# A change to a kernel

A Trainium2 kernel in Tile for eight cores. Each change is traced through the code before it is run; then its result is given, and at the end why.

## The inputs

From the reference program:

~~~python
kernel_name = 'mk_seq_postln_d2_jaxref_r8_b4c302'
~~~

The reference program's inputs, by name, type and shape, before any split over the cores:

~~~text
L0_attn_x: bfloat16 [2, 512, 512]
L0_attn_Wqkv: bfloat16 [512, 384]
L0_attn_bqkv: bfloat16 [384]
L0_attn_Wo: bfloat16 [128, 512]
L0_attn_bo: bfloat16 [512]
L0_ffn_ln_w: bfloat16 [512]
L0_ffn_gate_w: bfloat16 [1792, 512]
L0_ffn_up_w: bfloat16 [1792, 512]
L0_ffn_down_w: bfloat16 [512, 1792]
L1_attn_w_qkv: bfloat16 [768, 512]
L1_attn_b_qkv: bfloat16 [768]
L1_attn_w_o: bfloat16 [512, 512]
L1_attn_b_o: bfloat16 [512]
L1_ffn_gate_w: bfloat16 [513, 3]
L1_ffn_gate_b: bfloat16 [3]
L1_ffn_w1: bfloat16 [3, 512, 512]
L1_ffn_b1: bfloat16 [3, 512]
L1_ffn_w2: bfloat16 [3, 512, 512]
L1_ffn_b2: bfloat16 [3, 512]
~~~

## The kernel

This version passes the check below.

~~~python
import random
import numpy as np
import concourse.bass as bass
from concourse import mybir
from concourse.libnrt import PhysicalAddress, get_dma_mask_from_physical, logical_to_physical_core_id
from concourse.masks import make_identity
BF = mybir.dt.bfloat16
F32 = mybir.dt.float32
A = mybir.AluOpType
ACT = mybir.ActivationFunctionType
AX = mybir.AxisListType.X
EPS = 1e-5
GROUPS = [list(range(8))]
C_COS, C_SIN, C_TXT, C_VIS, C_EPS, C_MASK, C_TGT, C_W = 0, 16, 32, 33, 34, 36, 76, 85
def input_shard_spec():
    return {"L0_attn_x": ("core_a", None, None)}
def routes(arm):
    first = arm.logical - arm.logical % 8
    phys = [logical_to_physical_core_id(first + r, arm.node_id_4, trn_type="TRN2") for r in range(8)]
    masks = [get_dma_mask_from_physical(p, phys[0]) for p in phys]
    pa = PhysicalAddress.from_phys(phys[0])
    count = [sum(bin(m).count("1") for m in masks[max(1, 4 * h):4 * h + 4]) for h in range(2)]
    return dict(pid=pa.pnc, routing_id=pa.rid, dma_engine_mask=masks[arm.logical % 8]), count
def core_table():
    t = np.zeros((8, 128, C_W), dtype=np.float32)
    inv = 1.0 / 10000.0 ** (np.arange(0, 16, 2, dtype=np.float32) / 16.0)
    nv = int(512 * 0.3)
    for c in range(8):
        pos = (c % 4) * 128 + np.arange(128, dtype=np.float32)
        ang = (pos[:, None] * inv[None, :]).astype(np.float32)
        t[c, :, C_COS:C_COS + 16] = np.repeat(np.cos(ang), 2, axis=1)
        s = np.sin(ang)
        t[c, :, C_SIN:C_SIN + 16] = np.stack([-s, s], axis=-1).reshape(128, 16)
        t[c, :, C_TXT] = (pos >= nv) / (float(512 - nv) * 512.0)
        t[c, :, C_VIS] = (pos < nv) / (float(nv) * 512.0)
        t[c, :, C_TGT:C_TGT + 9] = [0, 1, 2, 0, 1, 2, 1, 1, 0.5]
        t[c, :, C_EPS + 1] = 1e-8 / 512
        for r in range(8):
            for f in range(5):
                t[c, :, C_MASK + 8 * f + r] = float(r // 4 == c // 4 if f < 2 else r == 4 * (c // 4))
    return t
UNITS = [(0, 0), (0, 2), (0, 3), (0, 1), (1, 1), (1, 3), (1, 0), (1, 2)]
WEIGHTS = dict(k=1.54, S=2.31, m=-0.11, q=1.92, qe=1.55, T=0.88, pv=6.08, n=99, w=0.09, seed=4236, amp=0.2)
LAT = 0.18
def attention_order(units, W):
    ops = {}
    def op(name, eng, dur, deps=(), alloc=None, frees=None, key=0.0):
        ops[name] = dict(eng=eng, dur=dur, deps=list(deps), alloc=alloc, frees=frees, key=key)
    c = 1 / 1950.0
    need = {(0, 0): (0,), (0, 1): (0, 1), (1, 0): (2,), (1, 1): (2,)}
    for b in range(2):
        u0 = min(u for u, (bb, _) in enumerate(units) if bb == b)
        op(("prepk", b), "DP"[b], (0.2, 0.6)[b], key=-99 + b)
        op(("prep", b), "DP"[b], (0.14, 0.34)[b], [("prepk", b)], key=-98 + b)
        op(("prepm", b), "P", 0.34, key=-99 + 2 * b)
        op(("q0", b), "T", 512 * c, [("prep", b)], alloc="mm", key=u0 - W["k"] + 0.01)
        for t in range(2 - b):
            op(("k", b, t), "T", 512 * c, [("prepk", b)], alloc="mm", key=u0 - W["k"] - 0.02 + 0.01 * t)
        ku = u0 - W["k"]
        for x, cols in ((0, 128), (1, 384)) if b == 0 else ((2, 512),):
            dur = (0.052 + 0.00083 * cols, 0.065 + 0.00052 * cols)
            for j in range(4 if b == 0 else 1):
                t = j // 2
                e = "AD" if x == 1 else "DA"[t] if b == 0 else "A"
                op(("ke", b, j, x), e, dur if x == 1 else dur["AD".index(e)],
                   [("k", b, t)] + [("ke", 0, 2 * t + h, 0) for h in range(2) if x == 1], frees=("k", b, t),
                   key=ku - 0.02 + 0.01 * j + 0.2 * x)
            e = "AD" if x == 1 else "DA"[b]
            op(("qm", b, x), e, dur if x == 1 else dur["AD".index(e)], [("q0", b)] + [("qm", 0, 0)] * (x == 1),
               frees=("q0", b), key=ku + 0.2 * x)
        op(("qn", b), "D", 0.24, [("qm", b, 1 + b)], key=ku + 0.25)
        if b:
            for j in range(4):
                op(("kp", j), "P", 0.6, [("ke", 1, 0, 2)], key=ku + 0.2 + 0.1 * j)
    for u, (b, i) in enumerate(units):
        np_ = 2 if i >= 2 else 1
        n = (i + 1) * 128
        scols = {0: 512, 1: 1024, 2: 768, 3: 1024}[i]
        mdur = {0: 0.6, 1: 1.13, 2: 0.865, 3: 1.13}[i]
        for p in range(np_):
            op(("S", u, p), "T", scols * c, [("qm", b, x) for x in need[b, i > 0]] + ([("qn", b)] if i else []) + [
                ("kp", j) if b else ("ke", b, j, x) for j in range(4 * p // np_, 4 * (p + 1) // np_) for x in need[b, i > 0]], alloc="S",
               key=u - W["S"] + 0.5 * p)
            op(("max", u, p), "D", mdur, [("S", u, p)], frees=("S", u, p), key=u + 0.5 * p - W["m"])
        op(("qt", u), "T", 128 * c, [("prepm", b)] + [("max", u, p) for p in range(np_)], alloc="mm", key=u - W["q"])
        op(("qe", u), "A", 0.158, [("qt", u)], frees=("qt", u), key=u - W["qe"])
        per = {0: 4, 1: 2}.get(i, 1)
        for j in range(0, 4, per):
            w = per * n
            op(("T", u, j), "T", w * c, [("qe", u)], alloc="mm", key=u + 0.2 * j - W["T"])
            op(("exp", u, j), "A", 0.052 + 0.00083 * w, [("T", u, j)], frees=("T", u, j), key=u + 0.2 * j)
        for g in range(0, 4, max(per, 2)):
            gs = max(per, 2)
            op(("aff", u, g), "P", 0.579 if gs == 4 else 0.351, [("exp", u, j) for j in range(g, g + gs, per)],
               key=u + 0.2 * g)
            op(("pv", u, g), "T", gs * (i + 1) * 0.026, [("aff", u, g)], key=u + W["pv"] + 0.2 * g)
    for b in range(2):
        last = [("pv", u, g) for u, (bb, i) in enumerate(units) if bb == b for g in range(0, 4, 4 if i == 0 else 2)]
        op(("norm", b), "D", 0.75, last, key=99 if b else W["n"])
    rng = random.Random(W["seed"])
    for o in ops.values():
        o["key"] += W["amp"] * rng.gauss(0, 1)
    bufs = {"mm": 3, "S": 2}
    allocs = {t: [] for t in bufs}
    free_t = {e: 0.0 for e in "TDAP"}
    done, freed, left, order = {}, {}, {}, []
    todo = dict(ops)
    while todo:
        best = None
        for nme, o in todo.items():
            if any(d not in done for d in o["deps"]):
                continue
            if o["alloc"]:
                al = allocs[o["alloc"]]
                k = len(al) - bufs[o["alloc"]]
                if k >= 0 and al[k] not in freed:
                    continue
                fr = freed[al[k]] + 0.1 if k >= 0 else 0.0
            else:
                fr = 0.0
            for e in o["eng"]:
                dur = o["dur"] if not isinstance(o["dur"], tuple) else o["dur"]["AD".index(e)]
                t = max([free_t[e], fr] + [done[d][0] + (0 if done[d][1] == e else LAT) for d in o["deps"]])
                end = t + dur
                rank = (max(t, free_t[e]) + W["w"] * o["key"], end)
                if best is None or rank < best[0]:
                    best = (rank, nme, e, t, end)
        assert best is not None, list(todo)[:5]
        _, nme, e, t, end = best
        o = todo.pop(nme)
        done[nme] = (end, e)
        free_t[e] = end
        if o["alloc"]:
            allocs[o["alloc"]].append(nme)
        if o["frees"]:
            left[o["frees"]] = left.get(o["frees"], sum(p["frees"] == o["frees"] for p in ops.values())) - 1
            if left[o["frees"]] == 0:
                freed[o["frees"]] = end
        order.append((t, nme, e))
    order.sort(key=lambda x: x[0])
    return order, max(v[0] for v in done.values())
def kernel(tc, ins, outs):
    nc = tc.nc
    out = outs[0]
    PE, DVE, SC, GP = nc.tensor, nc.vector, nc.scalar, nc.gpsimd
    table = nc.inline_tensor(core_table().reshape(8 * 128, C_W), name="core_table")
    ET = mybir.EngineType
    with tc.tile_pool(name="sb", bufs=1) as sb, \
            tc.tile_pool(name="wk", bufs=2) as wk, \
            tc.tile_pool(name="ps", bufs=1, space=bass.MemoryType.PSUM) as ps, \
            tc.manual_schedule(engines={ET.PE, ET.DVE, ET.Activation, ET.Pool}):
        def mm2(shape=(128, 512), dt=F32, name="mm"):
            return ps.tile(list(shape), dt, name=name, tag="mm", bufs=3)
        def big(shape=(128, 2, 512), dt=F32, name="big"):
            return ps.tile(list(shape), dt, name=name, tag="big", bufs=2)
        def acc1(shape=(128, 512), dt=F32, name="acc1"):
            return ps.tile(list(shape), dt, name=name, tag="acc1", bufs=1)
        junk = sb.tile([128, 512], BF, name="junk")
        nc.vector.memset(junk[:], 0.0)
        tok0 = (nc.vector.partition_id() % 4) * 128
        idn = sb.tile([128, 128], BF, name="idn")
        make_identity(nc, idn[:])
        def warm(n, dst, cols, rhs=None):
            for _ in range(n):
                PE.matmul(dst, junk[:, 0:128], junk[:, 0:cols] if rhs is None else rhs, start=True, stop=True)
        x = ins["L0_attn_x"]
        xT = sb.tile([128, 4, 512], BF, name="xT")
        xoT = sb.tile([128, 4, 128], BF, name="xoT")
        wqk0 = sb.tile([128, 4, 384], BF, name="wqk0")
        wo0 = sb.tile([128, 512], BF, name="wo0")
        cst = sb.tile([128, C_W], F32, name="cst")
        rows = sb.tile([1, 1792], BF, name="rows")
        R_BO0, R_BQKV1, R_BO1 = 0, 512, 1280
        rows2 = sb.tile([128, 1536], BF, name="rows2")
        DVE.memset(rows2[:], 0.0)
        ones = sb.tile([128, 128], BF, name="ones")
        DVE.memset(ones[:], 1.0)
        b1c = sb.tile([4, 3, 128], BF, name="b1c")
        colsrc = sb.tile([4, 128], BF, name="colsrc")
        lnsrc = sb.tile([4, 128], BF, name="lnsrc")
        dmy = sb.tile([128, 1], F32, name="dmy")
        nhalf = sb.tile([128, 2], F32, name="nhalf")
        DVE.memset(nhalf[:], -0.5)
        gw = sb.tile([128, 4, 3], BF, name="gw")
        grow = sb.tile([1, 8], BF, name="grow")
        nc.sync.dma_start_transpose(out=xT[:], in_=x[0])
        for c0, c1 in ((0, 384),):
            nc.scalar.dma_start(out=wqk0[:, :, c0:c1],
                                in_=ins["L0_attn_Wqkv"][:, c0:c1].rearrange("(k p) f -> p k f", p=128))
        GP.dma_start(out=colsrc[0:3, :], in_=ins["L0_attn_bqkv"].rearrange("(a p) -> a p", p=128))
        GP.dma_start(out=lnsrc[:], in_=ins["L0_ffn_ln_w"].rearrange("(a p) -> a p", p=128))
        nc.scalar.dma_start(out=wo0[:], in_=ins["L0_attn_Wo"][:, :])
        SC.activation(dmy[:], nhalf[:, 0:1], ACT.Exp)
        GP.dma_start(out=rows[:, R_BO0:R_BO0 + 512], in_=ins["L0_attn_bo"].rearrange("(a f) -> a f", a=1))
        GP.dma_start(out=rows[:, R_BQKV1:R_BQKV1 + 768], in_=ins["L1_attn_b_qkv"].rearrange("(a f) -> a f", a=1))
        GP.dma_start(out=rows[:, R_BO1:R_BO1 + 512], in_=ins["L1_attn_b_o"].rearrange("(a f) -> a f", a=1))
        GP.dma_start(out=cst[:], in_=table[bass.ds(nc.gpsimd.partition_id() * 128, 128), :])
        NG = [(0, 896), (896, 896)]
        ND = [(0, 1024), (1024, 512), (1536, 256)]
        gT, uT, dT = [], [], []
        for g, (o, n) in enumerate(NG):
            t = sb.tile([128, 4, n], BF, name=f"gT{g}")
            nc.sync.dma_start_transpose(out=t[:], in_=ins["L0_ffn_gate_w"][o:o + n, :])
            gT.append(t)
            t = sb.tile([128, 4, n], BF, name=f"uT{g}")
            nc.sync.dma_start_transpose(out=t[:], in_=ins["L0_ffn_up_w"][o:o + n, :])
            uT.append(t)
        for g, (o, n) in enumerate(ND):
            t = sb.tile([128, n // 128, 512], BF, name=f"dT{g}")
            nc.sync.dma_start_transpose(out=t[:], in_=ins["L0_ffn_down_w"][:, o:o + n])
            dT.append(t)
        wqkv1 = sb.tile([128, 4, 768], BF, name="wqkv1")
        nc.sync.dma_start_transpose(out=wqkv1[:], in_=ins["L1_attn_w_qkv"][:, :])
        nc.sync.dma_start(out=b1c[:], in_=ins["L1_ffn_b1"].rearrange("e (t f) -> t e f", f=128))
        nc.sync.dma_start(out=rows2[0:1, :], in_=ins["L1_ffn_b2"].rearrange("e f -> (e f)").rearrange("(a f) -> a f", a=1))
        nc.sync.dma_start(out=gw[:], in_=ins["L1_ffn_gate_w"][0:512, :].rearrange("(k p) e -> p k e", p=128))
        nc.sync.dma_start(out=grow[:, 0:3], in_=ins["L1_ffn_gate_w"][512:513, :])
        nc.sync.dma_start(out=grow[:, 3:6], in_=ins["L1_ffn_gate_b"].rearrange("(a f) -> a f", a=1))
        wo1 = sb.tile([128, 4, 512], BF, name="wo1")
        ones1 = sb.tile([1, 128], BF, name="ones1")
        DVE.memset(ones1[:], 1.0)
        onesf = sb.tile([128, 128], F32, name="onesf")
        DVE.memset(onesf[:], 1.0)
        row0f = sb.tile([128, 128], F32, name="row0f")
        DVE.memset(row0f[:], 0.0)
        DVE.memset(row0f[0:1, :], 1.0)
        EPS2 = EPS * EPS / (1.0 + EPS)
        sts = [sb.tile([128, 15], F32, name=f"st{k}") for k in range(4)]
        for k in range(4):
            DVE.memset(sts[k][:, 12:14], 0.0)
            DVE.memset(sts[k][:, 14:15], 512.0 * (EPS if k else EPS2))
        rm = sb.tile([128, 1], F32, name="rm")
        DVE.memset(rm[:], 0.0)
        for j in range(4):
            DVE.memset(rm[32 * j:32 * j + 17, :], 1.0)
        BW = 98
        snd = sb.tile([128, 8, BW], BF, name="snd")
        rcv = sb.tile([128, 8, BW], BF, name="rcv")
        qm = sb.tile([128, 8, 4, 32], BF, name="qm")
        GP.memset(qm[:], 0.0)
        zk = [sb.tile([128, 4, 64], BF, name="zk0"), sb.tile([128, 4, 128], BF, name="zk1")]
        qA = sb.tile([128, 8, 4, 32], BF, name="qA")
        GP.memset(qA[:], 0.0)
        mA = sb.tile([128, 4, 15], BF, name="mA")
        mB = sb.tile([128, 4, 32], BF, name="mB")
        GP.memset(mA[:], 0.0)
        GP.memset(mB[:], 0.0)
        def steps(t, compare, o, fill):
            GP.affine_select(out=t, in_=t, pattern=[[45, 4], [3, 15]], compare_op=compare, fill=fill,
                             base=o, channel_multiplier=-1)
        steps(mB[:, :, 17:32], A.is_gt, 3, -2.0 ** 84)
        for o in range(3):
            steps(mA[:], A.not_equal, o, 2.0 ** (42 - 42 * o))
            steps(mB[:, :, 17:32], A.not_equal, o, -2.0 ** (42 * o - 58))
        GP.tensor_copy(qA[:, :, :, 17:32], mA[:].unsqueeze(1).to_broadcast([128, 8, 4, 15]))
        mBT = sb.tile([128, 128], BF, name="mBT")
        KB = [sb.tile([128, 4, 512], BF, name=f"KB{b}") for b in range(2)]
        kd = sb.tile([128, 512], BF, name="kd")
        GP.memset(snd[:, :, 80:81], 1.0)
        GP.memset(snd[:, :, 97:98], 1.0)
        ecst = sb.tile([128, 4], F32, name="ecst")
        GP.memset(ecst[:], float(np.e))
        Lp = sb.tile([128, 8], F32, name="Lp")
        GP.memset(Lp[:], -1e30)
        L1 = sb.tile([128, 8], F32, name="L1")
        GP.memset(L1[:], -1e30)
        gs = sb.tile([128, 8], F32, name="gs")
        GP.memset(gs[:], 0.0)
        cstb = sb.tile([128, 32], BF, name="cstb")
        og = [sb.tile([128, 4, 256], BF, name=f"og{i}") for i in range(4)]
        ind = sb.tile([4, 4, 128], BF, name="ind")
        def layernorm_stats(ys, n, k):
            st = sts[k]
            for h in range(2):
                DVE.bn_stats(st[:, 6 * h:6 * h + 6], ys[h])
            mv = wk.tile([128, 4], F32, name=f"mv{k}", tag="mv")
            DVE.bn_aggr(mv[:, 0:2], st[:])
            rs = wk.tile([128, 4], F32, name=f"rs{k}", tag="rs")
            DVE.tensor_scalar(mv[:, 2:3], mv[:, 0:1], -1.0, None, A.mult)
            if n > 1:
                DVE.tensor_scalar(mv[:, 3:4], mv[:, 1:2], EPS - EPS2, None, A.add)
                GP.tensor_tensor(rs[:, 1:2], mv[:, 1:2], nhalf[:, 0:1], A.pow)
                GP.tensor_tensor(rs[:, 3:4], rs[:, 1:2], mv[:, 2:3], A.mult)
            v_ = 3 if n > 1 else 1
            GP.tensor_tensor(rs[:, 0:1], mv[:, v_:v_ + 1], nhalf[:, 0:1], A.pow)
            GP.tensor_tensor(rs[:, 2:3], rs[:, 0:1], mv[:, 2:3], A.mult)
            return mv, rs
        def normalize(dst, ys, mv, rs, c_):
            SC.activation(dst[:, 256:512], ys[1], ACT.Identity, scale=rs[:, c_:c_ + 1], bias=rs[:, 2 + c_:3 + c_])
            DVE.tensor_scalar(dst[:, 0:256], ys[0], mv[:, 0:1], rs[:, c_:c_ + 1], A.subtract, A.mult)
        def transpose4(src, dst, k, scale=None, last=None):
            for h in range(2):
                tp = mm2((128, 2, 128), BF, name=f"tp{k}{h}") if h == 0 or last is None else last
                for c in range(2):
                    PE.transpose(tp[:, c, :], src[:, (2 * h + c) * 128:(2 * h + c + 1) * 128], idn[:])
                if scale is None:
                    (SC.copy if h else DVE.tensor_copy)(dst[:, 2 * h:2 * h + 2, :], tp[:])
                    continue
                for c in range(2 * h, 2 * h + 2):
                    if h == 0:
                        DVE.tensor_scalar(dst[:, c, :], tp[:, c, :], scale[:, c:c + 1], None, A.mult)
                    else:
                        SC.activation(dst[:, c, :], tp[:, c - 2, :], ACT.Identity, scale=scale[:, c:c + 1])
        H = [slice(0, 256), slice(256, 512)]
        jt = big(name="jt")[:, 0, :]
        warm(10, jt, 512)
        colp = mm2((128, 8), BF, name="colp")
        PE.transpose(colp[:, 0:3], colsrc[0:3, :], idn[0:3, 0:3])
        col = sb.tile([128, 8], F32, name="col")
        sc0 = 1.0 / float(np.sqrt(128.0))
        DVE.tensor_copy(xoT[:], xT[:, :, bass.ds(tok0, 128)])
        DVE.tensor_copy(col[:, 1:3], colp[:, 1:3])
        DVE.tensor_scalar(col[:, 0:1], colp[:, 0:1], sc0, None, A.mult)
        bvb = sb.tile([128, 128], BF, name="bvb")
        KS = [slice(0, 256), slice(256, 384), slice(384, 512)]
        kTp = [mm2((128, k.stop - k.start), F32, name=f"kTp{k.start}") for k in KS]
        kT = sb.tile([128, 512], BF, name="kT")
        def kmm(h):
            for c in range(4):
                PE.matmul(kTp[h][:], wqk0[:, c, 128:256], xT[:, c, KS[h]], start=c == 0, stop=c == 3)
        kmm(0)
        qTp = acc1((128, 128), F32, name="qTp")
        for c in range(4):
            PE.matmul(qTp[:], wqk0[:, c, 0:128], xoT[:, c, :], start=c == 0, stop=c == 3)
        kmm(1)
        kmm(2)
        qT = sb.tile([128, 128], BF, name="qT")
        SC.activation(kT[:, KS[0]], kTp[0][:], ACT.Identity, bias=col[:, 1:2])
        SC.activation(qT[:], qTp[:], ACT.Identity, bias=col[:, 0:1], scale=sc0)
        DVE.tensor_scalar(kT[:, KS[1]], kTp[1][:], col[:, 1:2], None, A.add)
        SC.activation(kT[:, KS[2]], kTp[2][:], ACT.Identity, bias=col[:, 1:2])
        DVE.tensor_copy(bvb[:], col[:, 2:3].to_broadcast([128, 128]))
        vp = big(name="vp")[:, 0, :]
        def vmm(t):
            for c in range(4):
                PE.matmul(vp[:, t * 128:(t + 1) * 128], xT[:, c, t * 128:(t + 1) * 128], wqk0[:, c, 256:384],
                          start=c == 0, stop=c == 3)
        vmm(0)
        s0 = big(name="s0")[:, 0, :]
        PE.matmul(s0, qT[:], kT[:], start=True, stop=True)
        m0 = sb.tile([128, 4], F32, name="m0")
        DVE.tensor_reduce(m0[:, 1:2], s0, axis=AX, op=A.max, negate=True)
        p0 = sb.tile([128, 512], BF, name="p0")
        SC.activation(p0[:], s0, ACT.Exp, bias=m0[:, 1:2], accum_out=m0[:, 2:3])
        for t in range(1, 4):
            vmm(t)
        lnp = mm2((128, 8), BF, name="lnp")
        PE.transpose(lnp[:, 0:4], lnsrc[:], idn[0:4, 0:4])
        DVE.tensor_scalar(col[:, 3:7], lnp[:, 0:4], float((1.0 + EPS) ** -0.5), None, A.mult)
        v0 = sb.tile([128, 4, 128], BF, name="v0")
        DVE.tensor_copy(v0[:].rearrange("p a b -> p (a b)"), vp)
        y0 = [acc1((128, 256), F32, name="y0a"), mm2((128, 256), F32, name="y0b")]
        y0 = [t[:] for t in y0]
        for h in range(2):
            PE.matmul(y0[h], ones1[:], rows[:, R_BO0 + 256 * h:R_BO0 + 256 * h + 256], start=True, stop=False)
            PE.matmul(y0[h], bvb[:], wo0[:, H[h]], start=False, stop=False)
            for c in range(2):
                PE.matmul(y0[h][:, c * 128:(c + 1) * 128], xoT[:, 2 * h + c, :], idn[:], start=False, stop=False)
        jt = big(name="jt")[:, 0, :]
        warm(2, jt, 512, kT[:])
        DVE.reciprocal(m0[:, 3:4], m0[:, 2:3])
        dg = sb.tile([128, 128], BF, name="dg")
        DVE.tensor_scalar(dg[:], idn[:], m0[:, 3:4], None, A.mult)
        pT0 = sb.tile([128, 4, 128], BF, name="pT0")
        for h in range(2):
            ptp = mm2((128, 2, 128), F32, name=f"ptp{h}")
            for t in range(2):
                PE.matmul(ptp[:, t, :], p0[:, (2 * h + t) * 128:(2 * h + t + 1) * 128], dg[:], start=True, stop=True)
            (SC.copy if h else DVE.tensor_copy)(pT0[:, 2 * h:2 * h + 2, :], ptp[:])
        SC.activation(dmy[:], pT0[:, 3, 0:1], ACT.Silu)
        oTp = big(name="oTp")[:, 0, 0:128]
        for t in range(4):
            PE.matmul(oTp, v0[:, t, :], pT0[:, t, :], start=t == 0, stop=t == 3)
        oT = sb.tile([128, 128], BF, name="oT")
        DVE.tensor_copy(oT[:], oTp)
        for h in range(2):
            PE.matmul(y0[h], oT[:], wo0[:, H[h]], start=False, stop=True)
        mBp = mm2((128, 128), BF, name="mBp")
        PE.transpose(mBp[:], mB[:].rearrange("p g c -> p (g c)"), idn[:])
        SC.copy(mBT[:], mBp[:])
        warm(7, jt, 512, p0[:])
        mv, rs = layernorm_stats(y0, 2, 0)
        nx = sb.tile([128, 512], BF, name="nx")
        normalize(nx, y0, mv, rs, 1)
        GP.tensor_copy(ind[:], idn[0:4, 0:4].unsqueeze(2).to_broadcast([4, 4, 128]))
        for o in og:
            GP.memset(o[:], 0.0)
        for b in range(2):
            GP.tensor_copy(KB[b][:].rearrange("p j (k c) -> p (j k) c", c=128),
                           mBT[:].unsqueeze(1).to_broadcast([128, 16, 128]))
        nxT = sb.tile([128, 4, 128], BF, name="nxT")
        transpose4(nx, nxT, "nx", scale=col[:, 3:7])
        warm(1, jt, 512, p0[:])
        x1 = sb.tile([128, 512], BF, name="x1")
        normalize(x1, y0, mv, rs, 0)
        y1 = [mm2(name="y1a")[:, 0:256], acc1(name="y1b")[:, 0:256]]
        aT = sb.tile([128, 14, 128], BF, name="aT")
        def gemm_gu(dst, w, t0, nt):
            for t in range(nt):
                for c in range(4):
                    PE.matmul(dst[:, t * 128:(t + 1) * 128], w[:, c, (t0 + t) * 128:(t0 + t + 1) * 128],
                              nxT[:, c, :], start=c == 0, stop=c == 3)
        for g, (o, n) in enumerate(NG):
            parts = [(0, 4), (4, 3)]
            gps = []
            for t0, nt in parts:
                gps.append(big(name="gp"))
                gemm_gu(gps[-1][:, 0, :], gT[g], t0, nt)
                if g == 0:
                    gemm_gu(gps[-1][:, 1, :], uT[g], t0, nt)
            if g == 0:
                for h in range(2):
                    PE.matmul(y1[h], idn[:], x1[:, H[h]], start=True, stop=False)
            for (t0, nt), gp in zip(parts, gps):
                if g:
                    gemm_gu(gp[:, 1, :], uT[g], t0, nt)
                w_ = nt * 128
                sg = wk.tile([128, 512], F32, name="sg", tag="sg")
                SC.activation(sg[:, 0:w_], gp[:, 0, 0:w_], ACT.Silu)
                a0 = 7 * g + t0
                DVE.tensor_tensor(aT[:, a0:a0 + nt, :].rearrange("p a b -> p (a b)"), sg[:, 0:w_],
                                  gp[:, 1, 0:w_], A.mult)
        SC.activation(dmy[:], aT[:, 13, 0:1], ACT.Exp)
        ti = 0
        for g, (o, n) in enumerate(ND):
            for t in range(n // 128):
                for h in range(2):
                    PE.matmul(y1[h], aT[:, ti, :], dT[g][:, t, H[h]], start=False, stop=ti == 13)
                ti += 1
        kvp = mm2((128, 256), F32, name="kvp")
        qps = [big(name=f"qp{h}")[:, 0, 0:256] for h in range(2)]
        jt = mm2(name="jt")[:]
        PE.matmul(kvp[:], ones1[:], rows[:, R_BQKV1 + 512:R_BQKV1 + 768], start=True, stop=False)
        for h in range(2):
            PE.matmul(qps[h], ones1[:], rows[:, R_BQKV1 + 256 * h:R_BQKV1 + 256 * h + 256], start=True, stop=False)
        warm(6, jt, 512, dT[2][:, 1, :])
        GP.tensor_copy(cstb[:], cst[:, 0:32])
        mv, rs = layernorm_stats(y1, 1, 1)
        cc1 = tc.collective(replica_groups=GROUPS, shared_outs=[rcv[:]], sems=1)
        cc = cc1.__enter__()
        x2 = sb.tile([128, 512], BF, name="x2")
        normalize(x2, y1, mv, rs, 0)
        x2T = sb.tile([128, 4, 128], BF, name="x2T")
        transpose4(x2, x2T, "x2")
        for c in range(4):
            PE.matmul(kvp[:], x2T[:, c, :], wqkv1[:, c, 512:768], start=False, stop=c == 3)
        for h in range(2):
            for c in range(4):
                PE.matmul(qps[h], x2T[:, c, :], wqkv1[:, c, H[h]], start=False, stop=c == 3)
        jt = acc1(name="jt")[:]
        gcon = sb.tile([128, 8], F32, name="gcon")
        grp = mm2((128, 8), F32, name="grp")
        PE.matmul(grp[:, 0:6], ones1[:], grow[:, 0:6], start=True, stop=True)
        warm(11, jt, 512, x2T[:].rearrange("p a b -> p (a b)"))
        def rope(src, nh, k, dt):
            s3 = src.rearrange("p (h d) -> p h d", d=16)
            s4 = src.rearrange("p (h i t) -> p h i t", i=8, t=2)
            tab = cst if dt == F32 else cstb
            cosb = tab[:, C_COS:C_COS + 16].unsqueeze(1).to_broadcast([128, nh, 16])
            sinb = tab[:, C_SIN:C_SIN + 16].rearrange("p (i t) -> p i t", t=2)
            ta = sb.tile([128, nh, 16], dt, name=f"ra{k}")
            tb = sb.tile([128, nh, 8, 2], dt, name=f"rb{k}")
            DVE.tensor_tensor(ta[:], s3, cosb, A.mult)
            for t in range(2):
                DVE.tensor_tensor(tb[:, :, :, t], s4[:, :, :, 1 - t],
                                  sinb[:, :, t].unsqueeze(1).to_broadcast([128, nh, 8]), A.mult)
            return ta, tb
        ka, kb = rope(kvp[:, 0:128], 8, "k", F32)
        SC.copy(snd[:, :, 81:97], kvp[:, 128:256].rearrange("p (s d) -> p s d", d=16))
        GP.tensor_tensor(snd[:, :, 64:80], ka[:], kb[:].rearrange("p h i t -> p h (i t)"), A.add)
        q1 = sb.tile([128, 256], BF, name="q1")
        SC.copy(q1[:], qps[1])
        for hf, eng, src, dt in ((0, GP, qps[0], F32), (1, DVE, q1[:], BF)):
            qa, qb = rope(src, 16, f"q{hf}", dt)
            eng.tensor_tensor(snd[:, 4 * hf:4 * hf + 4, 0:64].rearrange("p s (j d) -> p s j d", d=16),
                              qa[:].rearrange("p (s j) d -> p s j d", j=4),
                              qb[:].rearrange("p (s j) i t -> p s j (i t)", j=4), A.add)
        DVE.tensor_copy(gcon[:, 0:6], grp[:, 0:6])
        gcon0 = sb.tile([128, 3], F32, name="gcon0")
        DVE.tensor_scalar(gcon0[:], gcon[:, 3:6], row0f[:, 0:1], None, A.mult)
        DVE.tensor_scalar(rows2[0:1, 1024:1536], rows2[0:1, 1024:1536], 2.0, None, A.mult)
        (recv,) = cc.sems
        inc = cc.remote_dma_broadcast_einops(rcv[:], snd[:], remote_sem=recv, rearrange="R p S f -> S p R f")
        cc.wait_inc(recv, inc, acquire=[rcv[:]])
        cc1.__exit__(None, None, None)
        for eng, b in ((DVE, 0), (GP, 1)):
            if b:
                eng.tensor_copy(qm[:, 0:4, :, 0:16], rcv[:, 0:4, 0:64].rearrange("p r (j d) -> p r j d", d=16))
            eng.tensor_copy(zk[b][:].rearrange("p r (t c) -> p r t c", c=32),
                            rcv[:, 4 * b:4 * b + 4, 64:96].unsqueeze(2).to_broadcast([128, 4, 2 + 2 * b, 32]))
            eng.tensor_copy(qA[:, 4 * b:4 * b + 4, :, 0:16],
                            rcv[:, 4 * b:4 * b + 4, 0:64].rearrange("p r (j d) -> p r j d", d=16))
        GP.tensor_copy(qm[:, 4:8, :, 0:16], rcv[:, 4:8, 0:64].rearrange("p r (j d) -> p r j d", d=16))
        w1, w2 = [], []
        def load_weights():
            GP.tensor_copy(wo1[0:1, 0, 0:1], rcv[0:1, 7, 0:1])
            nc.sync.dma_start_transpose(out=wo1[:], in_=ins["L1_attn_w_o"][:, :])
            for w, nm, lst in ((ins["L1_ffn_w1"], "w1", w1), (ins["L1_ffn_w2"], "w2", w2)):
                for e in range(3):
                    t = sb.tile([128, 4, 512], BF, name=f"{nm}_{e}")
                    GP.tensor_copy(t[0:1, 0, 0:1], rcv[0:1, 7, 0:1])
                    nc.sync.dma_start(out=t[:], in_=w[e].rearrange("(k p) f -> p k f", p=128))
                    lst.append(t)
        snd2 = sb.tile([128, 8, 64], BF, name="snd2")
        rcv2 = sb.tile([128, 8, 64], BF, name="rcv2")
        if True:
            QT = [sb.tile([128, 512], BF, name=f"QT{b}") for b in range(2)]
            QM = [sb.tile([128, 512], BF, name=f"QM{b}") for b in range(2)]
            def k_tr(b, t):
                kt = mm2((128, 512), BF, name="ktr")
                rws = slice(0, 128) if b else slice(64 * t, 64 * t + 64)
                for i in range(4):
                    PE.transpose(kt[rws, i * 128:(i + 1) * 128], zk[b][:, i, :], idn[:])
                return kt
            def q0_tr(b):
                t = mm2((128, 512), BF, name="q0tr")
                for i in range(4):
                    PE.transpose(t[:, i * 128:(i + 1) * 128], qA[:, 4 * b + i].rearrange("p j d -> p (j d)"), idn[:])
                return t
            PIECE = [slice(0, 128), slice(128, 512), slice(0, 512)]
            def k_ev(b, j, x, eng):
                r, c = slice(32 * j, 32 * j + 17), PIECE[x]
                dst, src = (kd[:], ev["k", 1, 0][:]) if b else (KB[0][r, j, c], ev["k", 0, j // 2][r, c])
                (SC.copy if eng == "A" else DVE.tensor_copy)(dst, src)
            def q_cp(b, x, eng):
                (SC.copy if eng == "A" else DVE.tensor_copy)(QM[b][:, PIECE[x]], ev["q0", b][:, PIECE[x]])
            units = UNITS
            NU = len(units)
            ovt, Sg, qas, pT = {}, {}, {}, {}
            def parts(u):
                return 2 if units[u][1] >= 2 else 1
            def s_mm(u, p):
                if p >= parts(u):
                    return
                b, i = units[u]
                n = (i + 1) * 128
                S = big(name="S")
                nh = 4 // parts(u)
                w = min(n, 512) if i >= 2 else 512 // (4 if i == 0 else 2)
                heads = S[:].rearrange("p a k -> p (a k)")[:, 0:nh * (512 if i >= 2 else w)].rearrange(
                    "p (j k) -> p j k", j=nh)[:, :, 0:n]
                Sg[u, p] = heads
                d = slice(i * 128, n)
                for jj in range(nh):
                    j = nh * p + jj
                    if i:
                        PE.matmul(heads[:, jj, 0:i * 128], QT[b][:, d], KB[b][:, j, 0:i * 128], start=True, stop=True)
                    PE.matmul(heads[:, jj, d], QM[b][:, d], KB[b][:, j, d], start=True, stop=True)
            def s_max(u, p):
                if p >= parts(u):
                    return
                b, i = units[u]
                nh = 4 // parts(u)
                DVE.tensor_reduce(qm[:, 4 * b + i, nh * p:nh * p + nh, 16], Sg[u, p], axis=AX, op=A.max, negate=True)
            def q_tr(u):
                b, i = units[u]
                qat = mm2((128, 128), BF, name="qat")
                PE.transpose(qat[:], qm[:, 4 * b + i].rearrange("p j d -> p (j d)"), idn[:])
                return qat
            def q_ev(u, qat):
                qas[u] = wk.tile([128, 128], BF, name="qas", tag="qas", bufs=8)
                SC.copy(qas[u][:], qat[:])
            def t_mm(u, j):
                b, i = units[u]
                n = (i + 1) * 128
                per = {0: 4, 1: 2}.get(i, 1)
                T = mm2(name="T")
                Th = T[:].rearrange("p (j k) -> p j k", j=per)[:, :, 0:n]
                for jj in range(per):
                    for kk in range(i + 1):
                        PE.matmul(Th[:, jj, kk * 128:(kk + 1) * 128], KB[b][:, j + jj, kk * 128:(kk + 1) * 128],
                                  qas[u][:], start=True, stop=True)
                return Th, per, n
            def t_exp(u, j, Th, per, n):
                if u not in pT:
                    pT[u] = wk.tile([128, 4, 512], BF, name="pT", tag="pT", bufs=8)
                SC.activation(pT[u][:, j:j + per, 0:n], Th, ACT.Exp, scale=0.25)
            def aff(u, g):
                b, i = units[u]
                gs = 4 if i == 0 else 2
                d = pT[u][:, g:g + gs, i * 128:(i + 1) * 128]
                GP.affine_select(out=d, in_=d, pattern=[[0, gs], [1, 128]], compare_op=A.is_ge,
                                 fill=0.0, base=0, channel_multiplier=-1)
            def pv(u, g):
                b, i = units[u]
                if b not in ovt:
                    ovt[b] = acc1(name=f"ov{b}")
                for j in range(g, g + (4 if i == 0 else 2)):
                    for kk in range(i + 1):
                        o = (4 * i + j) * 17
                        PE.matmul(ovt[b][:, o:o + 17], pT[u][:, j, kk * 128:(kk + 1) * 128],
                                  rcv[:, 4 * b + kk, 81:98], start=kk == 0, stop=kk == i)
            def norm(b):
                o3 = ovt[b][:, 0:272].rearrange("p (a d) -> p a d", d=17)
                ri = wk.tile([128, 16], F32, name="ri", tag="ri")
                DVE.reciprocal(ri[:], o3[:, :, 16])
                DVE.tensor_tensor(snd2[:, 4 * b:4 * b + 4, :].rearrange("p r (j d) -> p (r j) d", d=16),
                                  o3[:, :, 0:16], ri[:].unsqueeze(2).to_broadcast([128, 16, 16]), A.mult)
            ev = {}
            order, _ = attention_order(UNITS, WEIGHTS)
            lastT = max(n for n, (_, nm, _) in enumerate(order) if nm[0] == "T")
            for n, (_, (kind, *a), eng) in enumerate(order):
                if n == lastT + 1:
                    hpa, hpb = big(name="hpa"), big(name="hpb")
                    warm(4, hpb[:, 1, :], 512, idn[:].unsqueeze(1).to_broadcast([128, 4, 128]))
                if kind == "q0":
                    ev["q0", a[0]] = q0_tr(a[0])
                elif kind == "k":
                    ev["k", a[0], a[1]] = k_tr(*a)
                elif kind == "ke":
                    k_ev(*a, eng)
                elif kind == "qm":
                    q_cp(*a, eng)
                elif kind == "qn":
                    b = a[0]
                    DVE.tensor_scalar(QT[b][:, 128:512], QM[b][:, 128:512], rm[:, 0:1], None, A.mult)
                elif kind == "kp":
                    r = slice(32 * a[0], 32 * a[0] + 17)
                    GP.tensor_copy(KB[1][r, a[0], :], kd[r, :])
                    if a[0] == 3:
                        load_weights()
                elif kind == "S":
                    s_mm(*a)
                elif kind == "max":
                    s_max(*a)
                elif kind == "qt":
                    ev["qt", a[0]] = q_tr(a[0])
                elif kind == "qe":
                    q_ev(a[0], ev["qt", a[0]])
                elif kind == "T":
                    ev["T", a[0], a[1]] = t_mm(*a)
                elif kind == "exp":
                    t_exp(*a, *ev["T", a[0], a[1]])
                elif kind == "aff":
                    aff(*a)
                elif kind == "pv":
                    pv(*a)
                elif kind == "norm" and a[0] == 0:
                    norm(0)
            SC.activation(dmy[:], pT[7][:, 0, 0:1], ACT.Gelu)
            norm(1)
        with tc.collective(replica_groups=GROUPS, shared_outs=[rcv2[:]], sems=1) as cc:
            (recv,) = cc.sems
            inc = cc.remote_dma_broadcast_einops(rcv2[:], snd2[:], remote_sem=recv, rearrange="R p S f -> S p R f")
            cc.wait_inc(recv, inc, acquire=[rcv2[:]])
        aoT = sb.tile([128, 4, 128], BF, name="aoT")
        hps, jt = [hpa[:, 0, :], hpa[:, 1, :], hpb[:, 0, :]], hpb[:, 1, :]
        warm(5, jt, 512, x2T[:].rearrange("p a b -> p (a b)"))
        y2 = [mm2(name="y2a")[:, 0:256], acc1(name="y2b")[:, 0:256]]
        for h in range(2):
            PE.matmul(y2[h], ones1[:], rows[:, R_BO1 + 256 * h:R_BO1 + 256 * h + 256], start=True, stop=False)
            PE.matmul(y2[h], idn[:], x2[:, H[h]], start=False, stop=False)
        transpose4(rcv2[:].rearrange("p r f -> p (r f)"), aoT, "ao")
        for c in range(4):
            for h in range(2):
                PE.matmul(y2[h], aoT[:, c, :], wo1[:, c, H[h]], start=False, stop=c == 3)
        for e in range(3):
            PE.matmul(hps[e], b1c[:, e, :], ind[:].rearrange("p a b -> p (a b)"), start=True, stop=False)
        eps = {2: mm2(name="ep2")}
        def bias2(e):
            PE.matmul(eps[e][:], ones[:], rows2[:, e * 512:(e + 1) * 512], start=True, stop=False)
        warm(3, jt, 512, aoT[:].rearrange("p a b -> p (a b)"))
        bias2(2)
        mv, rs = layernorm_stats(y2, 1, 2)
        x3 = sb.tile([128, 512], BF, name="x3")
        normalize(x3, y2, mv, rs, 0)
        absum = sb.tile([128, 2], F32, name="absum")
        xab = sb.tile([128, 256], F32, name="xab")
        DVE.tensor_reduce(absum[:, 0:1], x3[:, H[0]], axis=AX, op=A.add, apply_absolute_value=True)
        SC.activation(xab[:], x3[:, H[1]], ACT.Abs, accum_out=absum[:, 1:2])
        x3T = sb.tile([128, 4, 128], BF, name="x3T")
        transpose4(x3, x3T, "x3", last=jt.bitcast(BF)[:, 0:256].rearrange("p (c t) -> p c t", c=2))
        eps[0] = mm2(name="ep0")
        bias2(0)
        hTs = [sb.tile([128, 512], BF, name=f"hT{e}") for e in range(3)]
        ORDER = (0, 2, 1)
        def gemm1(e, cs):
            for c in cs:
                for t in range(4):
                    o = slice(t * 128, (t + 1) * 128)
                    PE.matmul(hps[e][:, o], w1[e][:, c, o], x3T[:, c, :], start=False, stop=t == 3 and c == 3)
        lgp = acc1((128, 8), F32, name="lgp")
        for c in range(4):
            PE.matmul(lgp[:, 0:3], x3T[:, c, :], gw[:, c, :], start=c == 0, stop=c == 3)
        gemm1(0, (0, 1))
        lx = sb.tile([128, 8], F32, name="lx")
        lg = sb.tile([128, 8], F32, name="lg")
        DVE.scalar_tensor_tensor(lx[:, 0:2], cst[:, C_TXT:C_TXT + 2], absum[:, 0:1], cst[:, C_EPS:C_EPS + 2],
                                 A.mult, A.add)
        DVE.scalar_tensor_tensor(lx[:, 0:2], cst[:, C_TXT:C_TXT + 2], absum[:, 1:2], lx[:, 0:2], A.mult, A.add)
        DVE.scalar_tensor_tensor(lx[:, 2:5], lgp[:, 0:3], row0f[:, 0:1], gcon0[:], A.mult, A.add)
        DVE.tensor_tensor(lg[:, 0:3], lgp[:, 0:3], gcon[:, 3:6], A.add)
        gx = acc1((128, 8), F32, name="gx")
        PE.matmul(gx[:, 0:5], onesf[:], lx[:, 0:5], start=True, stop=True)
        gemm1(0, (2, 3))
        SC.activation(hTs[0][:], hps[0], ACT.Tanh)
        DVE.tensor_copy(gs[:, 0:5], gx[:, 0:5])
        gr = sb.tile([128, 8, 8], F32, name="gr")
        with tc.collective(replica_groups=GROUPS, shared_outs=[gr[:]], sems=1) as cc:
            (recv,) = cc.sems
            inc = cc.remote_dma_broadcast_einops(gr[:], gs[:], remote_sem=recv, repeat="R p f -> S p R f")
            cc.wait_inc(recv, inc, acquire=[gr[:]])
        gemm1(2, range(4))
        th = sb.tile([128, 512], F32, name="th")
        SC.activation(th[:], hps[2], ACT.Tanh, scale=0.5)
        gemm1(1, range(4))
        SC.activation(hTs[1][:], hps[1], ACT.Gelu)
        gsel = sb.tile([128, 5, 8], F32, name="gsel")
        gt = sb.tile([128, 8], F32, name="gt")
        DVE.tensor_tensor(gsel[:], gr[:, :, 0:5].rearrange("p r f -> p f r"),
                          cst[:, C_MASK:C_MASK + 40].rearrange("p (f r) -> p f r", r=8), A.mult)
        DVE.tensor_reduce(gt[:, 0:5], gsel[:], axis=AX, op=A.add)
        rv = sb.tile([128, 1], F32, name="rv")
        DVE.reciprocal(rv[:], gt[:, 1:2])
        ratio = sb.tile([128, 1], F32, name="ratio")
        DVE.tensor_tensor(ratio[:], gt[:, 0:1], rv[:], A.mult)
        DVE.scalar_tensor_tensor(Lp[:, 0:3], gcon[:, 0:3], ratio[:], lg[:, 0:3], A.mult, A.add)
        DVE.scalar_tensor_tensor(L1[:, 0:3], gcon[:, 0:3], ratio[:], gt[:, 2:5], A.mult, A.add)
        s1 = sb.tile([128, 8], F32, name="s1")
        rank = sb.tile([128, 8], mybir.dt.uint32, name="rank")
        so = sb.tile([128, 8], F32, name="so")
        DVE.max(so[:], Lp[:])
        df = sb.tile([128, 2], F32, name="df")
        DVE.tensor_scalar(df[:], so[:, 1:3], so[:, 0:1], None, A.subtract)
        ge = sb.tile([128, 2], F32, name="ge")
        GP.tensor_tensor(ge[:], ecst[:, 0:2], df[:], A.pow)
        DVE.scalar_tensor_tensor(hTs[2][:], th[:], 1.0, hps[2], A.add, A.mult)
        DVE.max(s1[:], L1[:])
        DVE.max_index(rank[:], s1[:], L1[:])
        sel = sb.tile([128, 2, 3], F32, name="sel")
        DVE.tensor_tensor(sel[:], rank[:, 0:2].unsqueeze(2).to_broadcast([128, 2, 3]),
                          cst[:, C_TGT:C_TGT + 6].rearrange("p (a e) -> p a e", e=3), A.is_equal)
        gm = sb.tile([128, 4], F32, name="gm")
        DVE.tensor_scalar(gm[:, 0:1], ge[:, 0:1], 1.0 + 1e-8, 1.0 + 1e-8, A.mult, A.add)
        DVE.scalar_tensor_tensor(gm[:, 1:2], ge[:, 1:2], 1e-8, gm[:, 0:1], A.mult, A.add)
        tsel = sb.tile([128, 3], F32, name="tsel")
        DVE.scalar_tensor_tensor(tsel[:], sel[:, 1, :], ge[:, 0:1], sel[:, 0, :], A.mult, A.add)
        DVE.reciprocal(gm[:, 2:3], gm[:, 1:2])
        ce = sb.tile([128, 4], F32, name="ce")
        DVE.scalar_tensor_tensor(ce[:, 0:3], tsel[:], gm[:, 2:3], cst[:, C_TGT + 6:C_TGT + 9], A.mult, A.mult)
        for e in (0, 2):
            for t in range(4):
                PE.matmul(eps[e][:], hTs[e][:, t * 128:(t + 1) * 128], w2[e][:, t, :], start=False, stop=t == 3)
        e1 = [mm2(name="ep1a")[:, 0:256], acc1(name="ep1b")[:, 0:256]]
        y3 = [big(name=f"y3{h}")[:, 0, 0:256] for h in range(2)]
        for h in range(2):
            PE.matmul(e1[h], ones[:], rows2[:, 512 + 256 * h:768 + 256 * h], start=True, stop=False)
            for t in range(4):
                PE.matmul(e1[h], hTs[1][:, t * 128:(t + 1) * 128], w2[1][:, t, H[h]], start=False, stop=t == 3)
        se = [sb.tile([128, 512], BF, name=f"se{e}") for e in range(3)]
        DVE.scalar_tensor_tensor(se[0][:], eps[0][:], ce[:, 0:1], x3[:], A.mult, A.add)
        SC.activation(se[2][:], eps[2][:], ACT.Copy, scale=ce[:, 2:3])
        DVE.tensor_scalar(se[1][:, H[0]], e1[0], ce[:, 1:2], None, A.mult)
        SC.activation(se[1][:, H[1]], e1[1], ACT.Copy, scale=ce[:, 1:2])
        for h in range(2):
            for e in (0, 2, 1):
                PE.matmul(y3[h], idn[:], se[e][:, H[h]], start=e == 0, stop=e == 1)
        ccx = tc.collective(replica_groups=GROUPS, shared_outs=[o[:] for o in og], sems=4)
        cc = ccx.__enter__()
        mv, rs = layernorm_stats(y3, 1, 3)
        x4 = sb.tile([128, 512], BF, name="x4")
        normalize(x4, y3, mv, rs, 0)
        nc.sync.dma_start(out=out[0, 0:128, :], in_=x4[:])
        far = sb.tile([128, 1], F32, name="far")
        if True:
            for arm in tc.SwitchCoreId([ET.Pool], n=512):
                rank = arm.logical % 8
                send, count = routes(arm)
                half = rank // 4
                for c in range(2):
                    if half and c == 0:
                        GP.tensor_copy(far[:], x4[:, 255:256])
                    if rank:
                        cc.remote_dma(og[2 * half + c][:, rank % 4, :], x4[:, H[c]], remote_sem=cc.sems[2 * half + c],
                                      **send)
                if rank == 0:
                    cc.wait_entry_barrier(synchronizes=[o[:] for o in og])
                    for i in range(4):
                        cc.wait_inc(cc.sems[i], count[i // 2], acquire=[og[i][:]])
        ccx.__exit__(None, None, None)
        for i, eng in enumerate((nc.sync, nc.scalar, nc.sync, nc.scalar)):
            r0 = 1 if i < 2 else 0
            eng.dma_start(out=out[i // 2].rearrange("(r p) f -> p r f", p=128)[:, r0:4, H[i % 2]], in_=og[i][:, r0:4, :])
~~~

## The check

Each version is built for the chip and then run in the instruction-level simulator with its race detector on. The run must end, and the outputs must be finite and agree with the reference within bounds. A version can fail by a data race, a semaphore race, a deadlock, NaN or inf, wrong values, a read of memory that it has not written, or a refusal by the build. The simulator fills memory that was never written with NaN and refuses most reads of bytes that still belong to an earlier tile. Tile gives a tile its slot at its first write; tiles of one tag take their slots in the order in which the code first writes them, while other ready work may be reordered; a deadlock over slots is found when the kernel is built. The race detector takes semaphore waits and drains, with what follows from them, as order. Queue order serves between TensorE's matmuls and transposes, except in the row-tile case below; on another engine it does not order a compute instruction's write after an earlier compute instruction's read, whatever the distance. It also counts as data races, when nothing orders them, two engines on one PSUM bank and 32-partition quadrant, reads included; two matmuls from different row tiles of one tiling mode into one bank and quadrant; and two Pool instructions in which different Q7 cores both read or both write the same 16 partitions, the cores being counted from each operand's start partition. A wait on an engine's compute instruction covers its earlier compute instructions. Most reads of SBUF or PSUM bytes last written under another tensor's name are refused, padding included.

## Change 1, to the kernel above

~~~diff
--- before.py
+++ after.py
@@ -39,8 +39,8 @@
             for f in range(5):
                 t[c, :, C_MASK + 8 * f + r] = float(r // 4 == c // 4 if f < 2 else r == 4 * (c // 4))
     return t
-UNITS = [(0, 0), (0, 2), (0, 3), (0, 1), (1, 1), (1, 3), (1, 0), (1, 2)]
-WEIGHTS = dict(k=1.54, S=2.31, m=-0.11, q=1.92, qe=1.55, T=0.88, pv=6.08, n=99, w=0.09, seed=4236, amp=0.2)
+UNITS = [(0, 0), (0, 2), (0, 1), (0, 3), (1, 3), (1, 0), (1, 2), (1, 1)]
+WEIGHTS = dict(k=3.3, S=-1.4, m=0.56, q=-0.21, qe=3.22, T=-2.95, pv=6.52, n=99, w=0.028, seed=826655, amp=0.2)
 LAT = 0.18
 def attention_order(units, W):
     ops = {}
~~~

### Trace

1. The diff has one hunk with two lines.
 - `UNITS`: batch 0 becomes i = 0,2,1,3 (was 0,2,3,1), and batch 1 becomes 3,0,2,1 (was 1,3,0,2).
 - `WEIGHTS`: new priorities and seed; `n=99` and `amp=0.2` stay. These set the instruction order over tags "mm" (3), "big" (2), "acc1" (1), "qas" and "pT" (8 each). No shape, semaphore or operand changes.

2. Is every unit still present? The eight pairs are b in 0,1 with i in 0..3, once each. `pv` writes `o = (4 * i + j) * 17`, so columns 0 to 271 of each batch's `ov` are filled whatever the order. `norm` reads `ovt[b][:, 0:272]`. Closed by the index.

3. Hard-coded unit: `SC.activation(dmy[:], pT[7][:, 0, 0:1], ACT.Gelu)`. Unit 7 is now (1,1), so n = 256, and `t_exp` at j=0 writes `pT[7][:, 0:2, 0:256]`. Column 0 is written, and the line follows the loop. `qas` and `pT` have 8 buffers for 8 units, so no reuse occurs.

4. Could an instruction be emitted before its producer? `t = max([free_t[e], fr] + [done[d][0] ...])` starts each op no earlier than its dependencies end, and `order.sort` goes by t.
 - S for b=0, i>0 lists `qm` 0 and 1, `qn` and `ke` pieces 0 and 1.
 - S for b=1 lists `qm` piece 2 and `kp`, plus `qn` if i>0.
 - T lists `qe`, which follows `qt`, all maxes and so all heads of S.
 KB, QT, QM and `qm` column 16 are written before use. Batch 1 starting with i=3 makes no difference, since QT needs `qn(1)`, which is listed.

5. Can `kp` come out of order under noise? Keys differ by 0.1 and noise has sigma 0.2, so j=3 may precede j=1. `load_weights` runs exactly once at j=3, well before `wo1` is used after the loop. The `kp` row blocks 32j..32j+16 are disjoint. Closed.

6. Modelled slots: "mm" and "S" need `al[k] in freed`. PE is a single engine, so allocation order equals emission order. A freeing op (`qe`, `exp`, `ke`, `qm`, `max`) needs no slot of its own tag, so the `assert best is not None` should hold. `hpa`/`hpb` come after the last T, hence after all S and their maxes. Their "big" slots are free by then.

7. Not modelled: "acc1" has one buffer. The first `pv` of batch 1 writes `ov1`, which waits for `norm(0)`. If PE places that `pv` before an S whose max stands before `norm(0)` on DVE, a cycle results. `norm(0)` carries 0.028*99 = 2.77 us of penalty, so it probably follows the remaining maxes. Does the last S precede the first batch-1 `pv`?

8. Times relative to the end of unit 4's second max. The maxes of u5, u6 (two) and u7 take 0.6, 0.865, 0.865 and 1.13. S(7,0) is the third S allocation after S(5,0), so it needs max(6,0) freed at about 1.47, plus 0.1: near 1.6. Its penalty is 8.4*0.028 = 0.24.
 First batch-1 pv, unit 4: 0.18 + qt 0.07 + 0.18 + qe 0.16 + 0.18 + T 0.26 + 0.18 + two exps 0.95 + 0.18 + aff 0.35 + 0.18 is about 2.9, with key 10.5*0.028 = 0.29. S(7,0) leads by about 1.2 us before contention. PE contention from ready T blocks of 0.26 us could consume part of that.

9. Could short unit 5, (1,0), overtake? Its max ends at 0.6, exp is possible near 1.8, ends 2.3, aff 0.58, pv near 3.2. That is also after S(7,0). If noise swaps u6 and u7, the last S needs the max of u7 at 1.73, still earlier.

10. Must batch 0's last `pv` precede? Unit 3's max ended 2.26 earlier; its four exps run from about -1.05 to 0.85, then aff and `pv` near 1.6. So batch-0 `pv` comes first on PE, and `norm(0)` has its producers ahead of the blocked `pv`. A late batch-1 S shifts unit 4's chain equally, so the gap remains. The estimate is not an exact replay of the seeded noise, but 0.2*0.028 = 0.006 us is negligible as a delay and matters only for ties.

11. Bank collisions and PSUM bits: the Trainium skill's PSUM page says `first_mm` clears bits over bank and quadrant. In `ov`, groups of 17 columns run start to stop one after another within `pv`, and PE is in order, so no two groups are open at once. S heads and T blocks use single-shot start/stop matmuls. Engine access to a bank is separated by tile dependencies.

12. Forecast: no certain fault was found. The riskiest access is batch 1's first write of `ovt[b] = acc1(name=f"ov{b}")` before `norm(0)`; step 8's slot condition `al[k] not in freed` puts S(7,0) ahead by about a microsecond. The remaining risk is a deadlock if the exact schedule differs. A pass is expected.

Verdict before the run: it passes the check (chance of passing: 82 in 100).

### Result

The version passed the check.

## Why change 1 passed

A near version deadlocked:

~~~text
concourse.bass_interp.DeadlockException: Deadlock detected!
Tile ov1_1024 (needed by I-1025, InstMatmult from kernel.py::591) is waiting for a slot of tag 'acc1' of pool 'ps' (bufs=1); all of that tag's slots are held by ov0_923.
If the tiles on a line above must be live at the same time, raise bufs= for their tag or give some of them another tag.
Core 0, ins I-1026, InstMatmult from kernel.py::591 deadlocked waiting for instruction I-1025, InstMatmult from kernel.py::591 to start in instruction I-1026
Core 0, ins I-1027, InstMatmult from kernel.py::591 deadlocked waiting for instruction I-1026, InstMatmult from kernel.py::591 to start in instruction I-1027
[cut]
~~~

From that version to this one:

~~~diff
--- before.py
+++ after.py
@@ -40,6 +40,6 @@
                 t[c, :, C_MASK + 8 * f + r] = float(r // 4 == c // 4 if f < 2 else r == 4 * (c // 4))
     return t
-UNITS = [(0, 0), (0, 2), (0, 3), (0, 1), (1, 3), (1, 2), (1, 0), (1, 1)]
-WEIGHTS = dict(k=3.75, S=1.56, m=1.09, q=3.38, qe=0.33, T=-0.42, pv=6.96, n=5, w=0.06, seed=821621, amp=0.4)
+UNITS = [(0, 0), (0, 2), (0, 1), (0, 3), (1, 3), (1, 0), (1, 2), (1, 1)]
+WEIGHTS = dict(k=3.3, S=-1.4, m=0.56, q=-0.21, qe=3.22, T=-2.95, pv=6.52, n=99, w=0.028, seed=826655, amp=0.2)
 LAT = 0.18
 def attention_order(units, W):
~~~

The riskiest place is tag "acc1" with `bufs=1`. `ov1` gets the slot only after `norm(0)` has read `ov0`. The scheduler does not model this: its `bufs = {"mm": 3, "S": 2}` omits "acc1", and the `pv` op has no `alloc`.

The deciding rule comes from the code and the message. On in-order PE, the first batch-1 `pv` must stand behind every batch-0 `pv`, and behind every S whose max precedes `norm(0)` on DVE. Otherwise it waits for a slot whose release stands behind it.

Here the drawn order meets that. Estimated from the end of unit 4's maxes, the last batch-0 `pv` comes near 1.6 us, S(7,0) near 1.6, and the first batch-1 `pv` near 2.9. The exact list was not replayed; the pass shows no cycle formed.

The near version's message names the risk: `ov1_1024` waits for 'acc1', "held by ov0_923". Only `UNITS` and `WEIGHTS` differ between the two, so those lines set the order that closed the cycle. The cut message does not say which instruction stood behind the blocked `pv`; likely a batch-0 `pv`, or an S that a max ahead of `norm(0)` needs. The deadlock was found while building, so nothing of it reaches a chip.

The trace in hindsight. The forecast was right. Steps 7 to 10 decided it: step 7 found the single "acc1" slot, and steps 8 to 10 put the last S and the batch-0 `pv` first. Recounted: max(6,0) frees at 1.465, plus 0.1 gives 1.57; unit 4's chain gives 2.87; batch 0's last `pv` about 1.57. The lead of S(7,0) is therefore 1.3 us, where step 8 says about 1.2; the slip does not change the order.

Step 12 is false in "`al[k] not in freed` puts S(7,0) ahead": that condition can only hold S(7,0) back; it leads because max(6,0) ends early.

Guesses: step 8's back-to-back maxes, and step 10's "A late batch-1 S shifts unit 4's chain equally", true for unit 4's own S but not for S(7,0). The pass settles step 8's doubt about PE contention and step 10's about exact replay, for this seed only.

To carry over. When a change redraws a generated instruction order, look for a single-slot tile that the scheduler's own slot model omits, here "acc1". Then check that everything its release needs stands ahead of the next tile's first write on each in-order queue.
